# A change to a kernel

A Trainium2 kernel in raw Bass. Each change is traced through the code before it is run; then its result is given, and at the end why.

## The inputs

From the reference program:

~~~python
kernel_name = 'mk_metaformer_d1_conv_nhwc128_2ec4f1'
~~~

The reference program's inputs, by name, type and shape:

~~~text
x: float32 [4, 32, 128, 128]
L0_conv_key_w: float32 [1, 16, 16, 9, 2]
L0_conv_key_skip_w: float32 [1, 16]
L0_conv_key_skip_b: float32 [16]
L0_conv_query_w: float32 [1, 16, 16, 9, 2]
L0_conv_query_skip_w: float32 [1, 16]
L0_conv_query_skip_b: float32 [16]
L0_conv_value_w: float32 [1, 16, 16, 9, 2]
L0_conv_value_skip_w: float32 [1, 16]
L0_conv_value_skip_b: float32 [16]
L0_conv_proj_w: float32 [16, 1, 32, 17, 2]
L0_conv_proj_skip_w: float32 [16, 1]
L0_conv_proj_skip_b: float32 [1]
L0_conv_norm1_g: float32 [1]
L0_conv_norm1_b: float32 [1]
L0_conv_attn_norm_g: float32 [1]
L0_conv_attn_norm_b: float32 [1]
L0_conv_norm2_g: float32 [1]
L0_conv_norm2_b: float32 [1]
L0_conv_mixer_w1: float32 [1, 1, 32, 17, 2]
L0_conv_mixer_skip_w1: float32 [1, 1]
L0_conv_mixer_skip_b1: float32 [1]
L0_conv_mixer_norm_g1: float32 [1]
L0_conv_mixer_norm_b1: float32 [1]
L0_conv_mixer_w2: float32 [1, 1, 32, 17, 2]
L0_conv_mixer_skip_w2: float32 [1, 1]
L0_conv_mixer_skip_b2: float32 [1]
L0_conv_mixer_norm_g2: float32 [1]
L0_conv_mixer_norm_b2: float32 [1]
L0_conv_mixer_out_g: float32 [1]
L0_conv_mixer_out_b: float32 [1]
L0_ffn_W: float32 [128, 128]
L0_ffn_V: float32 [128, 128]
L0_ffn_gamma: float32 [128]
L0_ffn_beta: float32 [128]
~~~

## The kernel

This version passes the check below. Parts that the changes do not touch are left out, as marked.

~~~python
from contextlib import ExitStack
import numpy as np
import concourse.bass as bass
from concourse import mybir
F32 = mybir.dt.float32
I32 = mybir.dt.int32
ALU = mybir.AluOpType
ACT = mybir.ActivationFunctionType
AX = mybir.AxisListType
NT, H, W = 128, 128, 128
NB, TB = 4, 32
NH, HG = 16, 4
MH, MW = 32, 16
MODES = MW * 2 * MH
LH, LW = 16, 8
NF = 65
PIX = H * W
LN_C_EPS, EPS = 1e-6, 1e-5
XC = 8
XR = H // XC
LN_DVE, LN_POOL = 4, 6
G4 = NT // 4
P2_T = 12
P2_MOVE = 128
LN2_ACT = (4, 3)
LAG_P2, LAG_M2 = 5, 7
LAG_LN, LAG_TR, LAG_MV, LAG_W, LAG_WX, LAG_BN = 6, 7, 8, 9, 10, 12
STEPS, BURN = 16, 8
GUESS = 0.5
Q = H // STEPS
CHUNKS = TB * Q
GR = NB
TOL = 1e-5
FUNCS = [("c", 0), ("c", 32)] + [("c", k) for k in range(1, 32)] + [("s", k) for k in range(1, 33)]
COS = {k: i for i, (f, k) in enumerate(FUNCS) if f == "c"}
SIN = {k: i for i, (f, k) in enumerate(FUNCS) if f == "s"}
SCALARS = ["norm1_g", "attn_norm_g", "attn_norm_b", "norm2_g", "norm2_b", "mixer_norm_g1",
           "mixer_norm_b1", "mixer_norm_g2", "mixer_out_g", "mixer_out_b", "mixer_skip_w1",
           "mixer_skip_b1", "mixer_skip_w2"]
ROW_AT = {n: (i, 1) for i, n in enumerate(SCALARS)}
for _i, _n in enumerate(["query_skip_w", "key_skip_w", "value_skip_w", "proj_skip_w"]):
    ROW_AT[_n] = (len(SCALARS) + NH * _i, NH)
ROW_W = len(SCALARS) + 4 * NH
ROW_AT["mixer_w1"] = (ROW_W, MH * 17 * 2)
ROW_AT["mixer_w2"] = (ROW_W + MH * 17 * 2, MH * 17 * 2)
ROW_N = ROW_W + 2 * MH * 17 * 2
def constants():
    n = np.arange(128)
    def func(f, k):
        a = 2 * np.pi * n * k / 128
        return np.cos(a) if f == "c" else np.sin(a)
# ... lines 52 to 87 left out
CONST, CONST_AT = constants()
def metaformer(nc, t, out):
# ... lines 90 to 93 left out
    with ctx:
        def sb(name, shape, dt=F32):
            return ctx.enter_context(nc.sbuf_tensor(name, shape, dt))
        def sem(name):
            return ctx.enter_context(nc.semaphore(name))
        PS = ctx.enter_context(nc.psum_tensor("PS", [128, 8, 512], F32))
        CST = sb("CST", [128, CONST.shape[1]])
        def const(name):
            a, n = CONST_AT[name]
            return CST[:, a:a + n]
        ident, basis, gram_fn, edge_fn = const("ident"), const("basis"), const("gram"), const("edge")
        row_modes, col_modes, basis17 = const("row_modes"), const("col_modes"), const("basis17")
        def const_on(name, n):
            a = CONST_AT[name][0]
            return CST[:, a:a + n]
# ... lines 109 to 111 left out
        BIG2 = sb("BIG2", [128, PIX])
        BIG3 = sb("BIG3", [128, PIX])
        SML = sb("SML", [128, 2624])
        FLAG = sb("FLAG", [1, 1], I32)
        def flat(a):
            n = 1
            for k in a.shape:
                n *= k
            names = "abcde"[:len(a.shape)]
            v = a.rearrange(" ".join(names) + " -> (" + " ".join(names) + ")") if len(names) > 1 else a
            return v.unsqueeze(0)
# ... lines 123 to 125 left out
        x_w = BIG2[:, :].rearrange("w (h t) -> w h t", t=NT)
        a0 = BIG2[:, :].rearrange("h (t w) -> h t w", w=W)
        rx = BIG2[:, 0:4096].rearrange("f (j t) -> f j t", t=NT)
        u_re = BIG2[:, 4096:6144].rearrange("m (n t) -> m n t", t=NT)
        u_im = BIG2[:, 6144:8192].rearrange("m (n t) -> m n t", t=NT)
        u_p = BIG2[:, 8192:10240].rearrange("m (n t) -> m n t", t=NT)
        u_q = BIG2[:, 10240:12288].rearrange("m (n t) -> m n t", t=NT)
        wr = BIG2[:, 12288:16384].rearrange("p (g w v h) -> p g w v h", g=4, v=2, h=MH)
        row_var = BIG3[:, 2816:2944]
        vr = BIG3[:, 2944:3072]
        p1 = BIG3[:, 0:NF * NT].rearrange("h (f t) -> h f t", t=NT)
        wcp = BIG3[0:NH, 8320:8320 + 1088 + 3 * 288 + 2]
        w_proj = wcp[:, 0:1088].rearrange("n (h w v) -> n h w v", h=MH, v=2)
        w_val = wcp[:, 1088:1376].rearrange("n (h w v) -> n h w v", h=LH, v=2)
        w_key = wcp[:, 1376:1664].rearrange("n (h w v) -> n h w v", h=LH, v=2)
        w_qry = wcp[:, 1664:1952].rearrange("n (h w v) -> n h w v", h=LH, v=2)
        wy = BIG3[0:NH, 10276:11300].rearrange("n (w v h) -> n w v h", v=2, h=MH)
        wtmp = BIG3[0:NH, 11300:11812].rearrange("n (w h) -> n w h", h=MH)
        aqk = BIG3[:, 12352:12416].rearrange("m (k n) -> m k n", n=NH)
        mqk = BIG3[:, 12320:12352].rearrange("m (k n) -> m k n", n=NH)
        wqk = BIG3[:, 12288:12304]
        qk_c = BIG3[0:NH, 7600:8112].rearrange("n (k w h) -> n k w h", k=4, h=LH)
        mqt = BIG3[:, 11940:11956]
        xlow = BIG3[:, 11300:11556].rearrange("t (v w h) -> t v w h", v=2, w=LW)
        xlow_t = BIG3[:, 11556:11812].rearrange("m (v t) -> m v t", v=2)
        edge_t = BIG3[0:64, 11812:11940]
        pswv = BIG3[:, 12304:12320]
        PRM = BIG3[:, 12544:12544 + ROW_N]
        gf = BIG3[:, 12416:12544]
        row_sum = BIG3[:, 14800:15312].rearrange("w (k t) -> w k t", t=NT)
        edge_x = BIG3[:, 11956:12212].rearrange("w (k t) -> w k t", t=NT)
        t0 = BIG3[:, 14800:15824]
        prob_t = BIG3[:, 15824:16336].rearrange("p (g t) -> p g t", g=4)
        scr = BIG3[:, 0:512].rearrange("t (n s) -> t n s", s=TB)
# ... lines 160 to 166 left out
        g_c = BIG3[:, 2080:2112]
        smax = BIG3[:, 2112:2128]
        ssum = BIG3[:, 2128:2144]
        cx = BIG3[:, 2144:3168]
        sq_dump = BIG3[:, 0:1024]
        xrep = BIG3[:, 4096:8192].rearrange("p (b w v h) -> p b w v h", b=4, v=2, h=MH)
        def prod(n):
            hg, b = n // 4, n % 4
            v = BIG2[:, 4096 + 2048 * b:6144 + 2048 * b] if hg % 2 else (
                BIG2[:, 2048 * b:2048 * b + 2048] if b < 2 else BIG3[:, 4096 + 2048 * b:6144 + 2048 * b])
            return v.rearrange("p (a w v h) -> p a w v h", a=2, v=2, h=MH)
        zt = BIG3[0:64, 0:4096].rearrange("k (t p) -> k t p", p=32)
        ta1 = BIG3[:, 4096:8192].rearrange("k (g n) -> k g n", n=H)
        y_m = BIG3[:, 8192:9216]
        ma = BIG3[:, 9216:10240]
# ... lines 182 to 193 left out
        def wx(g):
            v = BIG3[:, :].rearrange("d (b h t) -> d b h t", b=NB, t=TB)
            return v[:, 4 * g // TB, :, 4 * g % TB:4 * g % TB + 4]
        ts = SML[:, 0:1024]
        ln_w = SML[:, 0:1024].rearrange("w (k n) -> w k n", k=2)
        start_a = SML[:, 0:1024].rearrange("d (q t) -> d q t", q=Q)
        start_b = SML[:, 1600:2624].rearrange("d (q t) -> d q t", q=Q)
# ... lines 201 to 217 left out
        def s(name):
            if name not in scn:
                scn[name] = len(scn)
                assert len(scn) <= 54
            return sc[:, scn[name]:scn[name] + 1]
        def prm(name):
            a, n = ROW_AT[name]
            return PRM[:, a:a + n]
        def modes(a):
            return a.rearrange("t (w v h) -> t w v h", v=2, h=MH)
        z3_1 = BIG3[:, 4096:5632].rearrange("t (w k h) -> t w k h", k=3, h=MH)
        z3_2 = BIG3[:, 9216:10752].rearrange("t (w k h) -> t w k h", k=3, h=MH)
        wy_rows = nc.dram_tensor("wy_rows", [NH, MODES], F32).ap()
        sems = {}
        def S(name):
            if name not in sems:
                sems[name] = sem(name)
            return sems[name]
        def bank(k):
            return PS[:, k, :]
        cx_ps = PS[:, 0:2, :].rearrange("t a n -> t (a n)")
        y_ps = PS[:, 2:4, :].rearrange("t a n -> t (a n)")
        modes_ps = PS[:, 4:6, :].rearrange("t a n -> t (a n)")
# ... lines 241 to 244 left out
        def four(x, n):
            u, j = n // 2, n % 2
            return x[:, 8 * u:8 * u + 8, :].rearrange("h (a j t) w -> h a j (t w)", a=2, j=2)[:, :, j, :]
        def four_at(n):
            t = 8 * (n // 2) + 2 * (n % 2)
            return [t, t + 1, t + 4, t + 5]
        def halves(k):
            return bank(k).rearrange("h (a x) -> h a x", a=2)
        def emptied(e, name, n):
            if (n + 1) // 2:
                e.wait_ge(S(name + "_act"), (n + 1) // 2)
            if n // 2:
                e.wait_ge(S(name + "_dve"), n // 2)
        def empty(e, name, n0, n1, move):
            act = e is scalar_engine
            for n in range(n0, n1):
                if (n % 2 == 0) == act:
                    e.wait_ge(S(name + "_filled"), n + 1)
                    move(e, n).then_inc(S(name + ("_act" if act else "_dve")), 1)
        def copy(e, o, i):
            return e.activation(o, i, ACT.Copy) if e is scalar_engine else e.tensor_copy(o, i)
        def move_col(e, n):
            return copy(e, x_w[:, 4 * n:4 * n + 4, :].rearrange("w h t -> w (h t)"), bank(n % 4))
        def move_p1(e, n):
            k = P1_N[n]
            return copy(e, p1[:, :, 7 * n:7 * n + k],
                        PS[:, n % 4, 0:NF * k].rearrange("h (t f) -> h f t", f=NF))
        def move_rx(e, n):
            return copy(e, rx[:, 4 * n:4 * n + 4, :].rearrange("f j t -> f (j t)"), bank(n % 4))
        def move_zt(base):
            return lambda e, n: copy(e, zt[:, :, 4 * n:4 * n + 4],
                                     PS[0:64, base + n % 4, :].rearrange("k (p t) -> k t p", p=4))
        def move_ta(ta, base):
            return lambda e, n: copy(e, ta[:, 4 * n:4 * n + 4, :].rearrange("k g n -> k (g n)"),
                                     bank(base + n % 4))
        def move_p2(e, n):
            k = P2_N[n]
            return copy(e, p2[:, :, P2_T * n:P2_T * n + k],
                        PS[:, 6 + n % 2, 0:33 * k].rearrange("w (t f) -> w f t", f=33))
        def move_lnw(e, n):
            return copy(e, ln_w[:, n % 2].rearrange("w (h t) -> w t h", t=4),
                        bank(n % 2).rearrange("w (t h) -> w t h", t=4))
        def at(states, g, j):
            return states[:, :, bass.ds(j, 1), TB * g:TB * g + TB]
        def start(g):
            return start_a[:, :, TB * g:TB * g + TB].unsqueeze(2)
        def sums(g, dj):
            return PS[:, g + GR * dj, 0:Q * TB].rearrange("d (q j t) -> d q j t", q=Q, t=TB)
# ... lines 293 to 313 left out
        def _(sp):
            sp.dma_start(ident, t["const"][:, 0:128]).then_inc(S("ident_in"), 16)
            for c in range(XC):
                rows = slice(XR * c, XR * c + XR)
                sp.dma_start(x_t[:, rows, :], x_tok[:, rows, :]).then_inc(S(f"x_in{c}"), 16)
            sp.dma_start(CST[:, 128:], t["const"][:, 128:]).then_inc(S("const_in"), 16)
            for name, (a, n) in ROW_AT.items():
                sp.dma_start(PRM[:, a:a + n], flat(t[name]).to_broadcast([128, n])).then_inc(S("prm"), 16)
            sp.dma_start(wcp[:, 0:1088], t["proj_w"].rearrange("n o h w v -> n (o h w v)")).then_inc(S("w_in"), 16)
            for name, a in (("value_w", 1088), ("key_w", 1376), ("query_w", 1664)):
                sp.dma_start(wcp[:, a:a + 288], t[name].rearrange("o n h w v -> n (o h w v)")).then_inc(S("w_in"), 16)
            sp.dma_start(wcp[:, 1952:1953], t["value_skip_w"].rearrange("o n -> n o")).then_inc(S("w_in"), 16)
            sp.dma_start(wcp[:, 1953:1954], t["proj_skip_w"]).then_inc(S("w_in"), 16)
            sp.dma_start(w_t, t["W"]).then_inc(S("w_in"), 16)
            sp.dma_start(v_t, t["V"]).then_inc(S("w_in"), 16)
            sp.dma_start(s("gamma"), t["gamma"].unsqueeze(1)).then_inc(S("w_in"), 16)
            sp.dma_start(s("beta"), t["beta"].unsqueeze(1)).then_inc(S("w_in"), 16)
            sp.wait_ge(S("wy"), 4)
            sp.dma_start(wy_rows, wy.rearrange("n w v h -> n (w v h)")).then_inc(S("wy_out"), 16)
            sp.wait_ge(S("wy_out"), 16)
            sp.wait_ge(S("p1_filled"), len(P1_N))
            sp.wait_ge(S("edge_x"), 1)
            for hg in range(NH // HG):
                for n in range(HG):
                    sp.dma_start(wr[TB * n:TB * n + TB, hg].rearrange("s w v h -> s (w v h)"),
                                 wy_rows[HG * hg + n:HG * hg + n + 1, :].to_broadcast([TB, MODES])).then_inc(S("rep"), 16)
            sp.wait_ge(S("ts"), 1)
            sp.wait_ge(S("rx_filled"), 8)
            for b in range(NB):
                for n in range(HG):
                    sp.dma_start(xrep[TB * n:TB * n + TB, b].rearrange("s w v h -> s (w v h)"),
                                 ts[TB * b:TB * b + TB, :]).then_inc(S("rep"), 16)
            sp.wait_ge(S("y_filled"), 1)
            for g in range(G4):
                if g >= 3:
                    sp.wait_ge(S("xa"), g - 2)
                sp.dma_start(stage[:, g % 3, :, :],
                             x_row[:, 4 * g:4 * g + 4, :]).then_inc(S(f"stage_in{g % 3}"), 16)
            for g in range(G4):
                sp.wait_ge(S("result"), g + 1)
                sp.dma_start(out_row[:, 4 * g:4 * g + 4, :],
                             a0[:, 4 * g:4 * g + 4, :]).then_inc(S("stored"), 16)
            sp.wait_ge(S("stored"), 16 * G4)
        SMALL_IN = 10
        @block.gpsimd
        def _(pool):
            seq = [0]
            def link(ins):
                seq[0] += 1
                ins.then_inc(S("pool_seq"), 1)
                pool.wait_ge(S("pool_seq"), seq[0])
# ... lines 365 to 375 left out
            last.then_inc(S("qk_c"), 1)
            def b(part, lo=None, w=MW):
                v = w_proj[:, :, 1:1 + w, part] if lo is None else w_proj[:, lo, 1:1 + w, part]
                return v.rearrange("n h w -> n w h")
            def a(part, k):
                return w_val[:, 8 * k:8 * k + 8, 1:9, part].rearrange("n h w -> n w h")
            for part in range(2):
                link(pool.tensor_scalar(wy[:, :, part, :], b(part), wv, None, ALU.mult))
            for k, lo in enumerate(lows):
                tk = wtmp[:, 0:LW, 8 * k:8 * k + 8]
                for part, (p, q, op) in ((0, (0, 0, ALU.add)), (0, (1, 1, ALU.subtract)),
                                      (1, (0, 1, ALU.add)), (1, (1, 0, ALU.add))):
                    o = wy[:, 0:LW, part, lo]
                    link(pool.tensor_tensor(tk, b(p, lo, LW), a(q, k), ALU.mult))
                    link(pool.tensor_tensor(o, o, tk, op))
                for part in range(2):
                    o = wy[:, 0:LW, part, lo]
                    link(pool.tensor_scalar(tk, a(part, k), ps, None, ALU.mult))
                    pool.tensor_tensor(o, o, tk, ALU.add).then_inc(S("wy"), 1)
                    pool.wait_ge(S("wy"), 2 * k + part + 1)
            pool.wait_ge(S("m_low"), 1)
            mb = mqk[:, 1, :].unsqueeze(2).to_broadcast([128, NH, NT])
            xb = [xlow_t[:, k, :].unsqueeze(1).to_broadcast([128, NH, NT]) for k in range(2)]
            pool.tensor_tensor(u_p, mb, xb[1], ALU.mult).then_inc(S("u_prod"), 1)
            pool.tensor_tensor(u_q, mb, xb[0], ALU.mult).then_inc(S("u_prod"), 1)
            for hg in range(NH // HG):
                if hg == 0:
                    pool.wait_ge(S("rep"), 16 * 32)
                    pool.wait_ge(S("g_filled"), 1)
                    pool.wait_ge(S("s_filled"), 1)
                if hg >= 2:
                    pool.wait_ge(S("prod_used"), hg - 1)
                pool.tensor_tensor(prod(4 * hg + 3)[:, 0, :, 1, :], xrep[:, 3, :, 1, :], wr[:, hg, :, 0, :],
                                   ALU.mult).then_inc(S("prod_pool"), 1)
                for b in range(NB):
                    pool.tensor_tensor(prod(4 * hg + b)[:, 1, :, 1, :], xrep[:, b, :, 0, :], wr[:, hg, :, 1, :],
                                       ALU.mult).then_inc(S("prod_pool"), 1)
            pool.wait_ge(S("kap"), 1)
            pool.wait_ge(S("a0"), 32)
            pool.wait_ge(S("mix_filled"), 32)
# ... lines 416 to 445 left out
        def _(pe):
            def mm(o, l, rhs, start=True, stop=True, **k):
                return pe.matmul(o, l, rhs, start=start, stop=stop, **k)
            def tr(o, i):
                n = i.partition_size() if callable(i.partition_size) else i.partition_size
                return pe.matmul(o, i, ident[0:n, 0:n], is_transpose=True, start=True, stop=True)
            def gram(n):
                emptied(pe, "col", n + 1)
                for h in range(4 * n, 4 * n + 4):
                    last = mm(PS[:, 7, 0:128], x_w[:, h, :], x_w[:, h, :], h == 0, h == H - 1)
                return last
# ... lines 457 to 497 left out
            for j in range(8):
                if j >= 4:
                    emptied(pe, "rx", j - 3)
                for half in range(2):
                    o = PS[64 * half:64 * half + 64, j % 4, :]
                    f = 32 * half + 4 * j
                    last = mm(o, gram_fn, p1[:, f:f + 4, :])
                last.then_inc(S("rx_filled"), 1)
                if j == 4:
                    pe.wait_ge(S("xlow"), 1)
                    tr(PS[:, 4, 0:128], xlow[:, 0, :, :])
                    tr(PS[:, 4, 128:256], xlow[:, 1, :, :]).then_inc(S("xlow_filled"), 1)
            emptied(pe, "rx", 8)
            pe.wait_ge(S("gf"), 1)
            for j in range(32):
                mm(PS[:, 7, 0:128], rx[:, j, :], rx[:, j, :], j == 0, False)
            pe.wait_ge(S("edge_t"), 1)
            mm(PS[:, 7, 0:128], edge_t, edge_t, False, True).then_inc(S("g_filled"), 1)
            pe.wait_ge(S("g_s"), 1)
            tr(PS[:, 6, 384:512], g_s).then_inc(S("g_t_filled"), 1)
            pe.wait_ge(S("u"), 1)
            for part, u in enumerate((u_re, u_im)):
                for b in range(NB):
                    tb = slice(TB * b, TB * b + TB)
                    last = mm(PS[tb, 5, :], xlow_t[:, part, tb], u[:, :, tb], part == 0, part == 1,
                              skip_group_check=True)
            last.then_inc(S("s_filled"), 1)
            def attend(hg):
                for a in range(2):
                    pe.wait_ge(S("prod_dve"), 8 * hg + 4 * a + 4)
                    pe.wait_ge(S("prod_pool"), 5 * hg + 4 * a + 1)
                    for k in range(2):
                        for b in range(NB):
                            tb = slice(TB * b, TB * b + TB)
                            rhs = prod(4 * hg + b)[:, a, 8 * k:8 * k + 8, :, :].rearrange("p w v h -> p (w v h)")
                            last = mm(PS[tb, 2 + k, :], prob_t[:, hg, tb], rhs, hg == 0 and a == 0,
                                      hg == 3 and a == 1, skip_group_check=True)
                return last
# ... lines 536 to 539 left out
            pe.wait_ge(S("prob_t"), 1)
            attend(0).then_inc(S("prod_used"), 1)
            pe.wait_ge(S("cbd"), 1)
            tr(PS[:, 6, 0:128], cbd).then_inc(S("c_filled"), 1)
            attend(1).then_inc(S("prod_used"), 1)
            pe.wait_ge(S("cft"), 1)
            tr(PS[:, 6, 128:256], cft)
            mm(PS[:, 6, 256:384], cft, gf).then_inc(S("k1_filled"), 1)
            for k in range(2):
                last = mm(bank(k), cft, t0[:, 512 * k:512 * k + 512])
# ... lines 550 to 555 left out
            def transposes(i, z3, n, zb):
                if n % 4 == 0:
                    pe.wait_ge(S(f"z3_{i}"), n // 4 + 1)
                for p in range(4 * n, 4 * n + 4):
                    part, w = p // 16, p % 16
                    last = tr(PS[0:64, zb + n % 4, 128 * (p % 4):128 * (p % 4) + 128], z3[:, w, 1 - part:3 - part, :])
                last.then_inc(S(f"zt{i}_filled"), 1)
            def rows(i, ta, tb):
                for n in range(8):
                    if n >= 4:
                        emptied(pe, f"ta{i}", n - 3)
                    for g in range(4 * n, 4 * n + 4):
                        last = mm(PS[:, tb + n % 4, 128 * (g % 4):128 * (g % 4) + 128],
                                  zt[:, 4 * g:4 * g + 4, :], fr[0:64, :])
                    last.then_inc(S(f"ta{i}_filled"), 1)
# ... lines 571 to 591 left out
            def pair(u, ta, banks, filled):
                for a in range(2):
                    for j in range(2):
                        rows = slice(64 * j, 64 * j + 64)
                        last = mm(PS[:, banks[j], 256 * a:256 * a + 256], ta[rows, 2 * u + a, :],
                                  block_w[rows, 256 * j:256 * j + 256])
                        if a:
                            last.then_inc(S(filled), 1)
# ... lines 600 to 629 left out
            def skip_factors(n):
                if n == 4:
                    pe.wait_ge(S("dg2"), 1)
                    mm(PS[:, 3, 128:256], ones, dg)
                    pe.wait_ge(S("z0"), 1)
                    tr(PS[0:64, 3, 256:384], z0).then_inc(S("z0t_filled"), 1)
                if n == 7:
                    pe.wait_ge(S("z0t"), 1)
                    mm(PS[:, 3, 384:512], fr[0:64, :], z0t).then_inc(S("g0_filled"), 1)
# ... lines 639 to 683 left out
            def judge(p):
                pe.wait_ge(S("gap"), 1)
                tr(PS[0:1, 0, 0:128], s("gap")).then_inc(S("gap_filled"), 1)
# ... lines 687 to 695 left out
        def _(act):
            def load_table(function):
                act.activation(sc[0:1, 59:60], ident[0:1, 0:1], function)
            roots = [0]
            def root(o, i):
                roots[0] += 1
                act.wait_ge(S("root_of"), roots[0])
                act.activation(o, i, ACT.Sqrt).then_inc(S("root"), 1)
# ... lines 704 to 715 left out
            act.activation(w_t, PS[:, 5, 0:128], ACT.Copy)
            act.activation(v_t, PS[:, 5, 128:256], ACT.Copy).then_inc(S("wt"), 1)
            root(s("s1"), s("rt"))
            act.wait_ge(S("s1"), 1)
            empty(act, "p1", 0, len(P1_N), move_p1)
            act.wait_ge(S("t0"), 1)
            act.activation(ts, modes_ps, ACT.Copy, scale=s("s1")).then_inc(S("ts"), 1)
            empty(act, "rx", 0, 8, move_rx)
            load_table(ACT.Exp)
            act.wait_ge(S("s_shift"), 1)
            act.activation(prob, scr, ACT.Exp).then_inc(S("s_exp"), 1)
            act.wait_ge(S("pt_filled"), 1)
            act.activation(prob_t.rearrange("p g t -> p (g t)"), bank(4), ACT.Copy).then_inc(S("prob_t"), 1)
            load_table(ACT.Sqrt)
            act.wait_ge(S("cx_filled"), 1)
            act.activation(cx, cx_ps, ACT.Copy).then_inc(S("cx"), 1)
            act.wait_ge(S("cx"), 1)
            act.activation(sq_dump, cx, ACT.Square, accum_out=s("p_cx")).then_inc(S("p_cx"), 1)
            act.wait_ge(S("ma"), 1)
            act.activation(ztmp, ma, ACT.Square, accum_out=s("p_ma")).then_inc(S("p_ma"), 1)
            root(s("al"), s("rt"))
            root(s("rm"), s("rt"))
# ... lines 738 to 811 left out
        def _(dve):
            seq = [0]
            def link(ins):
                seq[0] += 1
                ins.then_inc(S("dve_seq"), 1)
                dve.wait_ge(S("dve_seq"), seq[0])
            TT, TS, STT = dve.tensor_tensor, dve.tensor_scalar, dve.scalar_tensor_tensor
            roots = [0]
            def ask_root(i, eps):
                TS(s("rt"), i, eps, None, ALU.add).then_inc(S("root_of"), 1)
            def inv_root(o, i, eps, times=None):
                ask_root(i, eps)
                take_root(o, times)
            def take_root(o, times=None):
                roots[0] += 1
                dve.wait_ge(S("root"), roots[0])
                link(dve.reciprocal(o, o))
                if times is not None:
                    link(TT(o, o, times, ALU.mult))
            def ln_rows(c, src, rows):
                for row in rows:
                    last = dve.bn_stats(ln_st[:, c % 2, row, :], src[:, XR * c + row, :])
                return last
            def ln_moments(c, src, rows, eps, keep):
                st = ln_st[:, c % 2]
                link(ln_rows(c, src, rows))
                d, m, dd, v = ln_tmp[:, 4, :], ln_tmp[:, 2 + c % 2, :], ln_tmp[:, 5, :], ln_tmp[:, 6, :]
                TT(m, st[:, :, 1], st[:, :, 4], ALU.add)
                TT(v, st[:, :, 2], st[:, :, 5], ALU.add)
                link(TT(d, st[:, :, 1], st[:, :, 4], ALU.subtract))
                TS(v, v, 1.0 / W, None, ALU.mult)
                link(STT(dd, d, 0.25, d, ALU.mult, ALU.mult))
                keep = keep[:, XR * c:XR * c + XR] if keep is not None else d
                link(TT(keep, dd, v, ALU.add))
                TS(ln_tmp[:, c % 2, :], keep, eps, None, ALU.add).then_inc(S("root_of"), 1)
            def ln_coefs(c, done):
                roots[0] += 1
                dve.wait_ge(S("root"), roots[0])
                rs, b = ln_r[:, XR * c:XR * c + XR], ln_b[:, XR * c:XR * c + XR]
                link(dve.reciprocal(rs, rs))
                STT(b, ln_tmp[:, 2 + c % 2, :], -0.5, rs, ALU.mult, ALU.mult).then_inc(S(done), 1)
                dve.wait_ge(S(done), c + 1)
# ... lines 854 to 873 left out
            dve.wait_ge(S("gf_filled"), 1)
            dve.tensor_copy(gf, PS[:, 7, 0:NT]).then_inc(S("gf"), 1)
            dve.wait_ge(S("wt"), 1)
            wq, wk = prm("query_skip_w"), prm("key_skip_w")
# ... lines 878 to 884 left out
                link(TT(mqk[:, part, :], mqk[:, part, :], mqt, op))
            link(TT(mqk[:, 0, :], mqk[:, 0, :], wqk, ALU.subtract))
            link(TS(mqk[:, :, :], mqk[:, :, :], 128.0, None, ALU.mult))
            emptied(dve, "col", 32)
            for k in range(8):
                empty(dve, "p1", 2 * k, 2 * k + 2, move_p1)
                half = slice(64 * (k % 2), 64 * (k % 2) + 64)
# ... lines 892 to 894 left out
            TT(edge_x[:, 0, :], row_sum[:, 0, :], row_sum[:, 2, :], ALU.subtract)
            TT(edge_x[:, 1, :], row_sum[:, 1, :], row_sum[:, 3, :], ALU.subtract).then_inc(S("edge_x"), 1)
            empty(dve, "p1", 16, len(P1_N), move_p1)
            dve.wait_ge(S("modes_filled"), 1)
            dve.tensor_copy(t0, modes_ps).then_inc(S("t0"), 1)
            dve.wait_ge(S("ts"), 1)
            dve.wait_ge(S("wy"), 4)
            tsm = modes(ts)
            for k, lo in enumerate((slice(0, 8), slice(24, 32))):
                last = dve.tensor_copy(xlow[:, :, :, 8 * k:8 * k + 8],
                                       tsm[:, 0:LW, :, lo].rearrange("t w v h -> t v w h"))
            last.then_inc(S("xlow"), 1)
            empty(dve, "rx", 0, 4, move_rx)
            dve.wait_ge(S("xlow_filled"), 1)
            dve.tensor_copy(xlow_t.rearrange("m v t -> m (v t)"), PS[:, 4, 0:256]).then_inc(S("m_low"), 1)
            empty(dve, "rx", 4, 8, move_rx)
            dve.wait_ge(S("edge_t_filled"), 1)
            dve.tensor_copy(edge_t, PS[0:64, 6, 256:384]).then_inc(S("edge_t"), 1)
            dve.wait_ge(S("m_low"), 1)
            mb = mqk[:, 0, :].unsqueeze(2).to_broadcast([128, NH, NT])
            xb = [xlow_t[:, k, :].unsqueeze(1).to_broadcast([128, NH, NT]) for k in range(2)]
            TT(u_re, mb, xb[0], ALU.mult)
            link(TT(u_im, mb, xb[1], ALU.mult))
            dve.wait_ge(S("g_filled"), 1)
            TS(g_s, PS[:, 7, 0:NT], s("s1"), None, ALU.mult).then_inc(S("g_s"), 1)
            dve.wait_ge(S("u_prod"), 1)
            TT(u_re, u_re, u_p, ALU.subtract)
            dve.wait_ge(S("u_prod"), 2)
            TT(u_im, u_im, u_q, ALU.add).then_inc(S("u"), 1)
            dve.wait_ge(S("g_t_filled"), 1)
            dve.memset(cbd, 0.0)
            for b in range(NB):
# ... lines 927 to 930 left out
            link(TT(stmp, wqk.unsqueeze(2).to_broadcast([128, NH, TB]),
                    g_c.unsqueeze(1).to_broadcast([128, NH, TB]), ALU.mult))
            dve.wait_ge(S("s_filled"), 1)
            link(TT(scr, stmp, PS[:, 5, :].rearrange("t (n s) -> t n s", s=TB), ALU.add))
            link(dve.tensor_reduce(smax, scr, AX.X, ALU.max))
            TT(scr, scr, smax.unsqueeze(2).to_broadcast([128, NH, TB]), ALU.subtract).then_inc(S("s_shift"), 1)
            def product_re(hg, b):
                n = 1 if b == 3 else 2
                TT(prod(4 * hg + b)[:, 0, :, 0:n], xrep[:, b, :, 0:n],
                   wr[:, hg, :, 0:1, :].to_broadcast([128, MW, n, MH]), ALU.mult).then_inc(S("prod_dve"), 1)
            dve.wait_ge(S("rep"), 16 * 32)
            product_re(0, 0)
            dve.wait_ge(S("s_exp"), 1)
            link(dve.tensor_reduce(ssum, prob, AX.X, ALU.add))
            link(dve.reciprocal(ssum, ssum))
            TT(prob, prob, ssum.unsqueeze(2).to_broadcast([128, NH, TB]), ALU.mult).then_inc(S("prob"), 1)
            dve.wait_ge(S("prob"), 1)
            def products(hg, b0=0):
                if hg >= 2:
                    dve.wait_ge(S("prod_used"), hg - 1)
                for b in range(b0, NB):
                    product_re(hg, b)
                for b in range(NB):
                    STT(prod(4 * hg + b)[:, 1, :, 0, :], xrep[:, b, :, 1, :], -1.0, wr[:, hg, :, 1, :],
                        ALU.mult, ALU.mult).then_inc(S("prod_dve"), 1)
            products(0, 1)
            link(TT(stmp, prob, pswv.unsqueeze(2).to_broadcast([128, NH, TB]), ALU.mult))
            link(dve.tensor_reduce(c32, stmp.rearrange("t n s -> t s n"), AX.X, ALU.add))
# ... lines 959 to 963 left out
            dve.wait_ge(S("c_filled"), 1)
            STT(cft, PS[:, 6, 0:NT], s("s1"), ident, ALU.mult, ALU.add).then_inc(S("cft"), 1)
            dve.wait_ge(S("k1_filled"), 1)
            link(dve.tensor_copy(cf, PS[:, 6, 128:256]))
# ... lines 968 to 1133 left out
            def add_z(b, dj, j):
                STT(sums(b, dj), wx_step[:, b, :, bass.ds(j, 1), :], s("bs"), sums(b, dj),
                    ALU.mult, ALU.add).then_inc(S("vy_wx"), 1)
            def sweep(n, k0, j0):
                for dj in range(0 if j0 == 0 else 1, 2):
                    for g in range(GR):
                        dve.wait_ge(S("vy"), GR * (k0 + dj - 1) + g + 1)
                        add_z(g, dj, j0 + dj)
                with dve.Fori(1, (STEPS - j0) // 2) as i:
                    for dj in range(2):
                        for g in range(GR):
                            dve.wait_ge(S("vy"), i * (2 * GR) + (GR * (k0 + dj - 1) + g + 1))
                            add_z(g, dj, i * 2 + (j0 + dj))
            def starts(k):
                for g in range(GR):
                    dve.wait_ge(S("state"), k * GR + (g + 1 - GR))
                    a, b = TB * g, TB * g + TB
                    last = y_s[:, :, STEPS - 1, a:b]
                    dve.tensor_copy(start_a[:, 1:Q, a:b], last[:, 0:Q - 1, :])
                    dve.tensor_copy(start_a[:, 0, a + 1:b], last[:, Q - 1, 0:TB - 1]).then_inc(S("start"), 1)
# ... lines 1154 to 1175 left out
_NAMES = ["x", "L0_conv_key_w", "L0_conv_key_skip_w", "L0_conv_query_w", "L0_conv_query_skip_w",
# ... lines 1177 to 1182 left out
def kernel(**inputs):
# ... lines 1184 to 1187 left out
    for name in _NAMES + ["const"]:
        a = np.ascontiguousarray(CONST if name == "const" else inputs[name])
        arrays[f"in_{name}"] = a
        tensors[name.replace("L0_conv_", "").replace("L0_ffn_", "")] = nc.dram_tensor(
            f"in_{name}", a.shape, mybir.dt.from_np(a.dtype), kind="ExternalInput").ap()
    out = nc.dram_tensor("out_x", inputs["x"].shape, F32, kind="ExternalOutput").ap()
# ... lines 1194 to 1197 left out
~~~

## The check

Each version is built for the chip and then run in the instruction-level simulator with its race detector on. The run must end, and the outputs must be finite and agree with the reference within bounds. A version can fail by a data race, a semaphore race, a deadlock, NaN or inf, wrong values, a read of memory that it has not written, or a refusal by the build. The simulator fills memory that was never written with NaN and refuses most reads of bytes that still belong to an earlier tile.

## Change 1, to the kernel above

~~~diff
--- before.py
+++ after.py
@@ -24,6 +24,9 @@
 P2_MOVE = 128
 LN2_ACT = (4, 3)
 LAG_P2, LAG_M2 = 5, 7
+POOL_B = [(3, 4)] * 4
+PROD_POOL = sum(b - a for a, b in POOL_B)
+PROD_DVE = NH - PROD_POOL
 LAG_LN, LAG_TR, LAG_MV, LAG_W, LAG_WX, LAG_BN = 6, 7, 8, 9, 10, 12
 STEPS, BURN = 16, 8
 GUESS = 0.5
@@ -126,11 +129,11 @@
         x_w = BIG2[:, :].rearrange("w (h t) -> w h t", t=NT)
         a0 = BIG2[:, :].rearrange("h (t w) -> h t w", w=W)
         rx = BIG2[:, 0:4096].rearrange("f (j t) -> f j t", t=NT)
-        u_re = BIG2[:, 4096:6144].rearrange("m (n t) -> m n t", t=NT)
-        u_im = BIG2[:, 6144:8192].rearrange("m (n t) -> m n t", t=NT)
-        u_p = BIG2[:, 8192:10240].rearrange("m (n t) -> m n t", t=NT)
-        u_q = BIG2[:, 10240:12288].rearrange("m (n t) -> m n t", t=NT)
-        wr = BIG2[:, 12288:16384].rearrange("p (g w v h) -> p g w v h", g=4, v=2, h=MH)
+        u_rr = BIG2[:, 4096:6144].rearrange("m (n t) -> m n t", t=NT)
+        u_ri = BIG2[:, 6144:8192].rearrange("m (n t) -> m n t", t=NT)
+        u_ir = BIG2[:, 8192:10240].rearrange("m (n t) -> m n t", t=NT)
+        u_ii = BIG3[:, 2144:4192].rearrange("m (n t) -> m n t", t=NT)
+        wr = BIG2[:, 10240:16384].rearrange("p (g w k h) -> p g w k h", g=4, k=3, h=MH)
         row_var = BIG3[:, 2816:2944]
         vr = BIG3[:, 2944:3072]
         p1 = BIG3[:, 0:NF * NT].rearrange("h (f t) -> h f t", t=NT)
@@ -139,21 +142,22 @@
         w_val = wcp[:, 1088:1376].rearrange("n (h w v) -> n h w v", h=LH, v=2)
         w_key = wcp[:, 1376:1664].rearrange("n (h w v) -> n h w v", h=LH, v=2)
         w_qry = wcp[:, 1664:1952].rearrange("n (h w v) -> n h w v", h=LH, v=2)
-        wy = BIG3[0:NH, 10276:11300].rearrange("n (w v h) -> n w v h", v=2, h=MH)
-        wtmp = BIG3[0:NH, 11300:11812].rearrange("n (w h) -> n w h", h=MH)
+        wy = BIG3[0:NH, 10276:11812].rearrange("n (w k h) -> n w k h", k=3, h=MH)
+        wtmp = BIG3[0:NH, 15824:16336].rearrange("n (w h) -> n w h", h=MH)
         aqk = BIG3[:, 12352:12416].rearrange("m (k n) -> m k n", n=NH)
         mqk = BIG3[:, 12320:12352].rearrange("m (k n) -> m k n", n=NH)
         wqk = BIG3[:, 12288:12304]
         qk_c = BIG3[0:NH, 7600:8112].rearrange("n (k w h) -> n k w h", k=4, h=LH)
         mqt = BIG3[:, 11940:11956]
-        xlow = BIG3[:, 11300:11556].rearrange("t (v w h) -> t v w h", v=2, w=LW)
-        xlow_t = BIG3[:, 11556:11812].rearrange("m (v t) -> m v t", v=2)
-        edge_t = BIG3[0:64, 11812:11940]
+        mqn = BIG3[:, 11956:11972]
+        xlow = SML[:, 0:256].rearrange("t (v w h) -> t v w h", v=2, w=LW)
+        xlow_t = SML[:, 256:512].rearrange("m (v t) -> m v t", v=2)
+        edge_t = SML[0:64, 512:640]
         pswv = BIG3[:, 12304:12320]
         PRM = BIG3[:, 12544:12544 + ROW_N]
         gf = BIG3[:, 12416:12544]
         row_sum = BIG3[:, 14800:15312].rearrange("w (k t) -> w k t", t=NT)
-        edge_x = BIG3[:, 11956:12212].rearrange("w (k t) -> w k t", t=NT)
+        edge_x = BIG3[:, 11972:12228].rearrange("w (k t) -> w k t", t=NT)
         t0 = BIG3[:, 14800:15824]
         prob_t = BIG3[:, 15824:16336].rearrange("p (g t) -> p g t", g=4)
         scr = BIG3[:, 0:512].rearrange("t (n s) -> t n s", s=TB)
@@ -167,14 +171,13 @@
         g_c = BIG3[:, 2080:2112]
         smax = BIG3[:, 2112:2128]
         ssum = BIG3[:, 2128:2144]
-        cx = BIG3[:, 2144:3168]
+        cx = BIG3[:, 14800:15824]
         sq_dump = BIG3[:, 0:1024]
-        xrep = BIG3[:, 4096:8192].rearrange("p (b w v h) -> p b w v h", b=4, v=2, h=MH)
+        xrep = BIG3[:, 4192:10336].rearrange("p (b w k h) -> p b w k h", b=4, k=3, h=MH)
+        PROD_AT = [(BIG2, 0), (BIG2, 1536), (BIG3, 10336), (BIG3, 2144)] + [(BIG2, 4096 + 1536 * b) for b in range(4)]
         def prod(n):
-            hg, b = n // 4, n % 4
-            v = BIG2[:, 4096 + 2048 * b:6144 + 2048 * b] if hg % 2 else (
-                BIG2[:, 2048 * b:2048 * b + 2048] if b < 2 else BIG3[:, 4096 + 2048 * b:6144 + 2048 * b])
-            return v.rearrange("p (a w v h) -> p a w v h", a=2, v=2, h=MH)
+            tile, a = PROD_AT[n % 8]
+            return tile[:, a:a + 1536].rearrange("p (w k h) -> p w k h", k=3, h=MH)
         zt = BIG3[0:64, 0:4096].rearrange("k (t p) -> k t p", p=32)
         ta1 = BIG3[:, 4096:8192].rearrange("k (g n) -> k g n", n=H)
         y_m = BIG3[:, 8192:9216]
@@ -194,7 +197,7 @@
         def wx(g):
             v = BIG3[:, :].rearrange("d (b h t) -> d b h t", b=NB, t=TB)
             return v[:, 4 * g // TB, :, 4 * g % TB:4 * g % TB + 4]
-        ts = SML[:, 0:1024]
+        ts = BIG3[:, 10336:11872].rearrange("t (w k h) -> t w k h", k=3, h=MH)
         ln_w = SML[:, 0:1024].rearrange("w (k n) -> w k n", k=2)
         start_a = SML[:, 0:1024].rearrange("d (q t) -> d q t", q=Q)
         start_b = SML[:, 1600:2624].rearrange("d (q t) -> d q t", q=Q)
@@ -227,7 +230,7 @@
             return a.rearrange("t (w v h) -> t w v h", v=2, h=MH)
         z3_1 = BIG3[:, 4096:5632].rearrange("t (w k h) -> t w k h", k=3, h=MH)
         z3_2 = BIG3[:, 9216:10752].rearrange("t (w k h) -> t w k h", k=3, h=MH)
-        wy_rows = nc.dram_tensor("wy_rows", [NH, MODES], F32).ap()
+        wy_rows = nc.dram_tensor("wy_rows", [NH, 3 * MW * MH], F32).ap()
         sems = {}
         def S(name):
             if name not in sems:
@@ -328,22 +331,22 @@
             sp.dma_start(v_t, t["V"]).then_inc(S("w_in"), 16)
             sp.dma_start(s("gamma"), t["gamma"].unsqueeze(1)).then_inc(S("w_in"), 16)
             sp.dma_start(s("beta"), t["beta"].unsqueeze(1)).then_inc(S("w_in"), 16)
-            sp.wait_ge(S("wy"), 4)
-            sp.dma_start(wy_rows, wy.rearrange("n w v h -> n (w v h)")).then_inc(S("wy_out"), 16)
+            sp.wait_ge(S("wy3"), 2)
+            sp.dma_start(wy_rows, wy.rearrange("n w k h -> n (w k h)")).then_inc(S("wy_out"), 16)
             sp.wait_ge(S("wy_out"), 16)
             sp.wait_ge(S("p1_filled"), len(P1_N))
             sp.wait_ge(S("edge_x"), 1)
             for hg in range(NH // HG):
                 for n in range(HG):
-                    sp.dma_start(wr[TB * n:TB * n + TB, hg].rearrange("s w v h -> s (w v h)"),
-                                 wy_rows[HG * hg + n:HG * hg + n + 1, :].to_broadcast([TB, MODES])).then_inc(S("rep"), 16)
-            sp.wait_ge(S("ts"), 1)
+                    sp.dma_start(wr[TB * n:TB * n + TB, hg].rearrange("s w k h -> s (w k h)"),
+                                 wy_rows[HG * hg + n:HG * hg + n + 1, :].to_broadcast([TB, 3 * MW * MH])).then_inc(S("rep"), 16)
+            sp.wait_ge(S("ts"), 3)
             sp.wait_ge(S("rx_filled"), 8)
             for b in range(NB):
                 for n in range(HG):
-                    sp.dma_start(xrep[TB * n:TB * n + TB, b].rearrange("s w v h -> s (w v h)"),
-                                 ts[TB * b:TB * b + TB, :]).then_inc(S("rep"), 16)
-            sp.wait_ge(S("y_filled"), 1)
+                    sp.dma_start(xrep[TB * n:TB * n + TB, b].rearrange("s w k h -> s (w k h)"),
+                                 ts[TB * b:TB * b + TB].rearrange("t w k h -> t (w k h)")).then_inc(S("rep"), 16)
+            sp.wait_ge(S("ma"), 1)
             for g in range(G4):
                 if g >= 3:
                     sp.wait_ge(S("xa"), g - 2)
@@ -380,36 +383,34 @@
             def a(part, k):
                 return w_val[:, 8 * k:8 * k + 8, 1:9, part].rearrange("n h w -> n w h")
             for part in range(2):
-                link(pool.tensor_scalar(wy[:, :, part, :], b(part), wv, None, ALU.mult))
+                link(pool.tensor_scalar(wy[:, :, 1 + part, :], b(part), wv, None, ALU.mult))
             for k, lo in enumerate(lows):
                 tk = wtmp[:, 0:LW, 8 * k:8 * k + 8]
                 for part, (p, q, op) in ((0, (0, 0, ALU.add)), (0, (1, 1, ALU.subtract)),
                                       (1, (0, 1, ALU.add)), (1, (1, 0, ALU.add))):
-                    o = wy[:, 0:LW, part, lo]
+                    o = wy[:, 0:LW, 1 + part, lo]
                     link(pool.tensor_tensor(tk, b(p, lo, LW), a(q, k), ALU.mult))
                     link(pool.tensor_tensor(o, o, tk, op))
                 for part in range(2):
-                    o = wy[:, 0:LW, part, lo]
+                    o = wy[:, 0:LW, 1 + part, lo]
                     link(pool.tensor_scalar(tk, a(part, k), ps, None, ALU.mult))
                     pool.tensor_tensor(o, o, tk, ALU.add).then_inc(S("wy"), 1)
                     pool.wait_ge(S("wy"), 2 * k + part + 1)
+            wy_re, wy_im = wy[:, :, 1, :], wy[:, :, 2, :]
+            link(pool.tensor_tensor(wy[:, :, 0, :], wy_re, wy_im, ALU.add))
+            pool.tensor_scalar(wy[:, :, 0, :], wy[:, :, 0, :], -1.0, None, ALU.mult).then_inc(S("wy3"), 1)
+            pool.tensor_tensor(wy_im, wy_im, wy_re, ALU.subtract).then_inc(S("wy3"), 1)
             pool.wait_ge(S("m_low"), 1)
-            mb = mqk[:, 1, :].unsqueeze(2).to_broadcast([128, NH, NT])
-            xb = [xlow_t[:, k, :].unsqueeze(1).to_broadcast([128, NH, NT]) for k in range(2)]
-            pool.tensor_tensor(u_p, mb, xb[1], ALU.mult).then_inc(S("u_prod"), 1)
-            pool.tensor_tensor(u_q, mb, xb[0], ALU.mult).then_inc(S("u_prod"), 1)
+            pool.tensor_tensor(u_ir, mqk[:, 1, :].unsqueeze(2).to_broadcast([128, NH, NT]),
+                               xlow_t[:, 0, :].unsqueeze(1).to_broadcast([128, NH, NT]), ALU.mult).then_inc(S("u_pool"), 1)
+            pool.wait_ge(S("rep"), 16 * 32)
+            pool.wait_ge(S("g_filled"), 1)
+            pool.wait_ge(S("s_filled"), 1)
             for hg in range(NH // HG):
-                if hg == 0:
-                    pool.wait_ge(S("rep"), 16 * 32)
-                    pool.wait_ge(S("g_filled"), 1)
-                    pool.wait_ge(S("s_filled"), 1)
                 if hg >= 2:
                     pool.wait_ge(S("prod_used"), hg - 1)
-                pool.tensor_tensor(prod(4 * hg + 3)[:, 0, :, 1, :], xrep[:, 3, :, 1, :], wr[:, hg, :, 0, :],
-                                   ALU.mult).then_inc(S("prod_pool"), 1)
-                for b in range(NB):
-                    pool.tensor_tensor(prod(4 * hg + b)[:, 1, :, 1, :], xrep[:, b, :, 0, :], wr[:, hg, :, 1, :],
-                                       ALU.mult).then_inc(S("prod_pool"), 1)
+                for b in range(*POOL_B[hg]):
+                    pool.tensor_tensor(prod(4 * hg + b), xrep[:, b], wr[:, hg], ALU.mult).then_inc(S("prod_pool"), 1)
             pool.wait_ge(S("kap"), 1)
             pool.wait_ge(S("a0"), 32)
             pool.wait_ge(S("mix_filled"), 32)
@@ -515,21 +516,24 @@
             mm(PS[:, 7, 0:128], edge_t, edge_t, False, True).then_inc(S("g_filled"), 1)
             pe.wait_ge(S("g_s"), 1)
             tr(PS[:, 6, 384:512], g_s).then_inc(S("g_t_filled"), 1)
-            pe.wait_ge(S("u"), 1)
-            for part, u in enumerate((u_re, u_im)):
+            pe.wait_ge(S("u_dve"), 2)
+            pe.wait_ge(S("u_pool"), 1)
+            pe.wait_ge(S("u_act"), 1)
+            for n, (part, u) in enumerate(((0, u_rr), (1, u_ri), (1, u_ir), (0, u_ii))):
                 for b in range(NB):
                     tb = slice(TB * b, TB * b + TB)
-                    last = mm(PS[tb, 5, :], xlow_t[:, part, tb], u[:, :, tb], part == 0, part == 1,
+                    last = mm(PS[tb, 5, :], xlow_t[:, part, tb], u[:, :, tb], n == 0, n == 3,
                               skip_group_check=True)
             last.then_inc(S("s_filled"), 1)
             def attend(hg):
+                pe.wait_ge(S("prod_pool"), sum(b - a for a, b in POOL_B[:hg + 1]))
+                pe.wait_ge(S("prod_dve"), 4 * (hg + 1) - sum(b - a for a, b in POOL_B[:hg + 1]))
                 for a in range(2):
-                    pe.wait_ge(S("prod_dve"), 8 * hg + 4 * a + 4)
-                    pe.wait_ge(S("prod_pool"), 5 * hg + 4 * a + 1)
                     for k in range(2):
                         for b in range(NB):
                             tb = slice(TB * b, TB * b + TB)
-                            rhs = prod(4 * hg + b)[:, a, 8 * k:8 * k + 8, :, :].rearrange("p w v h -> p (w v h)")
+                            v = prod(4 * hg + b)[:, 8 * k:8 * k + 8]
+                            rhs = v[:, :, 0::2, :] if a else v[:, :, 1:2, :].to_broadcast([128, 8, 2, MH])
                             last = mm(PS[tb, 2 + k, :], prob_t[:, hg, tb], rhs, hg == 0 and a == 0,
                                       hg == 3 and a == 1, skip_group_check=True)
                 return last
@@ -719,8 +723,16 @@
             act.wait_ge(S("s1"), 1)
             empty(act, "p1", 0, len(P1_N), move_p1)
             act.wait_ge(S("t0"), 1)
-            act.activation(ts, modes_ps, ACT.Copy, scale=s("s1")).then_inc(S("ts"), 1)
+            act.wait_ge(S("wy_out"), 16)
+            for part in range(2):
+                act.activation(ts[:, :, 2 - 2 * part, :], modes(modes_ps)[:, :, part, :], ACT.Copy,
+                               scale=s("s1")).then_inc(S("ts"), 1)
             empty(act, "rx", 0, 8, move_rx)
+            act.wait_ge(S("m_low"), 1)
+            act.wait_ge(S("rx_filled"), 8)
+            for n in range(NH):
+                last = act.activation(u_ii[:, n, :], xlow_t[:, 1, :], ACT.Copy, scale=mqn[:, n:n + 1])
+            last.then_inc(S("u_act"), 1)
             load_table(ACT.Exp)
             act.wait_ge(S("s_shift"), 1)
             act.activation(prob, scr, ACT.Exp).then_inc(S("s_exp"), 1)
@@ -885,6 +897,7 @@
                 link(TT(mqk[:, part, :], mqk[:, part, :], mqt, op))
             link(TT(mqk[:, 0, :], mqk[:, 0, :], wqk, ALU.subtract))
             link(TS(mqk[:, :, :], mqk[:, :, :], 128.0, None, ALU.mult))
+            link(TS(mqn, mqk[:, 1, :], -1.0, None, ALU.mult))
             emptied(dve, "col", 32)
             for k in range(8):
                 empty(dve, "p1", 2 * k, 2 * k + 2, move_p1)
@@ -897,13 +910,12 @@
             empty(dve, "p1", 16, len(P1_N), move_p1)
             dve.wait_ge(S("modes_filled"), 1)
             dve.tensor_copy(t0, modes_ps).then_inc(S("t0"), 1)
-            dve.wait_ge(S("ts"), 1)
-            dve.wait_ge(S("wy"), 4)
-            tsm = modes(ts)
-            for k, lo in enumerate((slice(0, 8), slice(24, 32))):
-                last = dve.tensor_copy(xlow[:, :, :, 8 * k:8 * k + 8],
-                                       tsm[:, 0:LW, :, lo].rearrange("t w v h -> t v w h"))
+            dve.wait_ge(S("ts"), 2)
+            for part in range(2):
+                for k, lo in enumerate((slice(0, 8), slice(24, 32))):
+                    last = dve.tensor_copy(xlow[:, part, :, 8 * k:8 * k + 8], ts[:, 0:LW, 2 - 2 * part, lo])
             last.then_inc(S("xlow"), 1)
+            TT(ts[:, :, 1, :], ts[:, :, 0, :], ts[:, :, 2, :], ALU.add).then_inc(S("ts"), 1)
             empty(dve, "rx", 0, 4, move_rx)
             dve.wait_ge(S("xlow_filled"), 1)
             dve.tensor_copy(xlow_t.rearrange("m v t -> m (v t)"), PS[:, 4, 0:256]).then_inc(S("m_low"), 1)
@@ -913,14 +925,10 @@
             dve.wait_ge(S("m_low"), 1)
             mb = mqk[:, 0, :].unsqueeze(2).to_broadcast([128, NH, NT])
             xb = [xlow_t[:, k, :].unsqueeze(1).to_broadcast([128, NH, NT]) for k in range(2)]
-            TT(u_re, mb, xb[0], ALU.mult)
-            link(TT(u_im, mb, xb[1], ALU.mult))
+            TT(u_rr, mb, xb[0], ALU.mult).then_inc(S("u_dve"), 1)
+            TT(u_ri, mb, xb[1], ALU.mult).then_inc(S("u_dve"), 1)
             dve.wait_ge(S("g_filled"), 1)
             TS(g_s, PS[:, 7, 0:NT], s("s1"), None, ALU.mult).then_inc(S("g_s"), 1)
-            dve.wait_ge(S("u_prod"), 1)
-            TT(u_re, u_re, u_p, ALU.subtract)
-            dve.wait_ge(S("u_prod"), 2)
-            TT(u_im, u_im, u_q, ALU.add).then_inc(S("u"), 1)
             dve.wait_ge(S("g_t_filled"), 1)
             dve.memset(cbd, 0.0)
             for b in range(NB):
@@ -934,25 +942,18 @@
             link(TT(scr, stmp, PS[:, 5, :].rearrange("t (n s) -> t n s", s=TB), ALU.add))
             link(dve.tensor_reduce(smax, scr, AX.X, ALU.max))
             TT(scr, scr, smax.unsqueeze(2).to_broadcast([128, NH, TB]), ALU.subtract).then_inc(S("s_shift"), 1)
-            def product_re(hg, b):
-                n = 1 if b == 3 else 2
-                TT(prod(4 * hg + b)[:, 0, :, 0:n], xrep[:, b, :, 0:n],
-                   wr[:, hg, :, 0:1, :].to_broadcast([128, MW, n, MH]), ALU.mult).then_inc(S("prod_dve"), 1)
+            def products(hg, b0=0, b1=None):
+                if hg >= 2:
+                    dve.wait_ge(S("prod_used"), hg - 1)
+                for b in range(b0, POOL_B[hg][0] if b1 is None else b1):
+                    TT(prod(4 * hg + b), xrep[:, b], wr[:, hg], ALU.mult).then_inc(S("prod_dve"), 1)
             dve.wait_ge(S("rep"), 16 * 32)
-            product_re(0, 0)
+            products(0, 0, 1)
             dve.wait_ge(S("s_exp"), 1)
             link(dve.tensor_reduce(ssum, prob, AX.X, ALU.add))
             link(dve.reciprocal(ssum, ssum))
             TT(prob, prob, ssum.unsqueeze(2).to_broadcast([128, NH, TB]), ALU.mult).then_inc(S("prob"), 1)
             dve.wait_ge(S("prob"), 1)
-            def products(hg, b0=0):
-                if hg >= 2:
-                    dve.wait_ge(S("prod_used"), hg - 1)
-                for b in range(b0, NB):
-                    product_re(hg, b)
-                for b in range(NB):
-                    STT(prod(4 * hg + b)[:, 1, :, 0, :], xrep[:, b, :, 1, :], -1.0, wr[:, hg, :, 1, :],
-                        ALU.mult, ALU.mult).then_inc(S("prod_dve"), 1)
             products(0, 1)
             link(TT(stmp, prob, pswv.unsqueeze(2).to_broadcast([128, NH, TB]), ALU.mult))
             link(dve.tensor_reduce(c32, stmp.rearrange("t n s -> t s n"), AX.X, ALU.add))
~~~

### Trace

1. The hunks in order.
   - Constants: `POOL_B`, `PROD_POOL`, `PROD_DVE` are added.
   - BIG2: `u_rr`, `u_ri`, `u_ir` at 4096, 6144, 8192, and `wr` grows to 10240:16384 with k=3. `u_ii` sits in BIG3 2144:4192.
   - BIG3 and SML: `wy` 10276:11812; `wtmp` to 15824:16336; `mqn` 11956:11972; `edge_x` to 11972:12228; `xlow`, `xlow_t`, `edge_t` to SML 0:640; `cx` to 14800:15824; `xrep` 4192:10336; `PROD_AT` gives eight slots of 1536; `ts` to BIG3 10336:11872.
   - DRAM and SP: `wy_rows` is 1536 wide; the waits become `wy3` 2, `ts` 3, and `ma` in place of `y_filled`.
   - Pool: `wy` parts move to k=1,2, a combination follows (`wy3`), then `u_ir` and whole products.
   - PE: score matmuls in four terms; `attend` reads k=1 broadcast, then `0::2`.
   - ACT: two `ts` writes, sixteen `u_ii` writes. DVE: `mqn`, `xlow`, the `ts` sum, fewer `u` operations, whole products.

2. Is the algebra right? Pool leaves wy0 = -(re+im), wy1 = re, wy2 = im-re. ACT writes `ts[:, :, 2 - 2 * part, :]`, so k=2 is re and k=0 is im; DVE writes k=1 = re+im. The products are p0 = -xi(wr+wi), p1 = wr(xr+xi), p2 = xr(wi-wr). p1+p0 is the real part and p1+p2 the imaginary part. `attend` with a=0 sends p1 to both v, and a=1 sends `0::2`, that is p0 and p2. Each rhs has 8*2*32 = 512 columns, one bank. The values agree.

3. Scores: the old sum is x0(m0x0 - m1x1) + x1(m0x1 + m1x0). The new terms are part 0 with m0x0, part 1 with m0x1, part 1 with m1x0, part 0 with x1 times `mqn` = -m1. Starts occur at n=0 only, once for each quadrant of bank 5, and the Trainium skill's PSUM page states that groups in different quadrants of one bank are independent. Same result.

4. Does Pool's in-place combination race? `link(... wy[:, :, 0, :], wy_re, wy_im, ALU.add)` waits `pool_seq`, so its output and its reads are finished. The `tensor_scalar` then touches k=0 only, and the last subtraction reads k=1,2 and writes k=2. The earlier `wy` adds were waited one by one. `wy3` reaches 2 only when both are done, so SP's store is covered.

5. Can `ts` land on `wy` while the store reads it? The ranges overlap in 10336:11812. ACT has `act.wait_ge(S("wy_out"), 16)` before its writes. `t0` is also waited, so DVE's PSUM read of banks 4 and 5 precedes ACT's. DVE waits `ts` 2, which only ACT's two increments can meet, since DVE's own follows. SP's wait of 3 needs all three.

6. Can the new wait close a cycle? ACT needs `wy_out`, SP needs `wy3`, and Pool's printed weight work before it needs nothing printed from `ts`. PE at j=4 needs `xlow`, which needs `ts` 2, which ACT issues before its rx moves. ACT then needs `m_low` and `rx_filled` 8. DVE gives `m_low` after `xlow_filled`, and its rx moves 5 and 7 do not await ACT. PE's score matmuls need `u_dve`, `u_pool`, `u_act`; DVE issues both `u_dve` increments before waiting `g_filled`. All of these progress.

7. `u_ii` in BIG3 2144:4192 overlays `p1` 0:8320. ACT waits `rx_filled` 8, the last PE read of `p1`. `ssum` ends at 2144, so it borders without overlap. `mqn` is linked on DVE well before `m_low`, which ACT waits. Scale takes a [128,1] fp32 operand, legal per the ScalarE page of the Trainium skill.

8. `xrep` 4192:10336 overlays `p1`, `wcp` (8320:10274) and the first 60 columns of `wy`. SP waits `rx_filled` 8; Pool's `wcp` reads precede `wy3`; the `wy` read ended at `wy_out`. `wr` 10240:16384 overlays `x_w`; SP waits `p1_filled` and `edge_x`, as it does for the upper part.
   `rep` counts 16+16 transfers, so 512 means every one is complete.

9. Product slots. n=0,1 lie in BIG2 0:3072 over `rx`: DVE waited `g_filled`, as does Pool. n=2 lies in BIG3 10336:11872, exactly `ts`: DVE waits `rep` 512, so the copies out of `ts` are complete. n=3 lies in 2144:3680 over `u_ii`: Pool waits `s_filled`, after which PE has read it. n=4..7 cover BIG2 4096:10240 over `u_rr`, `u_ri`, `u_ir`, behind `s_filled` on both writers (DVE waits it before `scr`).
   For hg=2, slots 0..3 are reused after `prod_used` 1; for hg=3, after 2.

10. Counts in `attend`: hg=0 wants pool 1, dve 3; hg=1 wants 2 and 6; hg=3 wants 4 and 12. DVE's printed `products(0, 0, 1)` gives 1 and `products(0, 1)` gives b=1,2, so 3. The later calls are left out, but each default call supplies 3. Both waits apply before either pass of a, since a whole product is one instruction.

11. Moved scratch. `wtmp` 15824:16336 meets `prob_t`; ACT writes that long after `wy_out`, hence after Pool's last `wtmp` use. Its earlier tenants, if any, are in left-out lines; `t0` ends at 15824 and PRM at 14797. `xlow` in SML follows `ts` 2, hence `t0`, the point after which ACT formerly overwrote SML 0:1024. DVE's removed `wy` wait protected `xlow` over the old `wtmp`, an overlap that no longer exists. `edge_x` 11972:12228 stays short of `wqk` at 12288 and above `mqn`.

12. `cx` now lies on `t0`. PE reads `t0` for banks 0 and 1, ACT writes `cx` after `cx_filled`, and the increment itself is in a left-out line; its name and position after those matmuls fit. Any further reader of `t0` would also be left out.
   ACT still reads `cx` for its Square. If `stage` covers these bytes, SP's new `ma` wait must imply that `p_cx` was seen by DVE. The definition of `stage` and the DVE lines around `ma` are left out, so this stays undecided. The shift from `y_filled` to `ma` suggests that the loads into `stage` are held until `cx` has served DVE.

13. Operand rules: Pool touches no PSUM in the new lines; ACT reads `modes_ps` and writes SBUF; each DVE two-input operation starts at partition 0 on both inputs, so no quadrant mismatch arises. The 0-step broadcast is a form already used on `wr`.

14. Weighing: no printed line fails. The riskiest new access is `prod(2)` over `ts`, closed by `dve.wait_ge(S("rep"), 16 * 32)`. The residual doubt is a race over `cx` and `stage` in left-out lines. The forecast is a pass.

Verdict before the run: it passes the check (chance of passing: 79 in 100).

### Result

The version passed the check. It also gave the right result on a Trainium2 chip.

## Why change 1 passed

A near version failed with a data race:

~~~text
RaceCondition: Single-core race (core 0)
WRITE(BIG3) without proper synchronization with prior op READ(BIG3) which is PE instruction #441, but this WRITE is only synchronized with PE instructions through #440.
Prior Instruction I-1257 :  PE Matmult wait:S[rx_dve]>=2 out=[dt.float32@PS_set+1536:[[4096, 64], [1, 512]]] in=[dt.float32@BIG3_set+3584:[[16384, 128], [1, 512]], dt.float32@CST_set+193:[[1416, 128], [1, 64]]] start_tensor_calc=True stop_tensor_calc=True tile_size=(128, 64) tile_position=(0, 0) 
[cut]
~~~

From that version to this one:

~~~diff
--- before.py
+++ after.py
@@ -730,4 +730,5 @@
             empty(act, "rx", 0, 8, move_rx)
             act.wait_ge(S("m_low"), 1)
+            act.wait_ge(S("rx_filled"), 8)
             for n in range(NH):
                 last = act.activation(u_ii[:, n, :], xlow_t[:, 1, :], ACT.Copy, scale=mqn[:, n:n + 1])
~~~

The fragile point is `u_ii`, in BIG3 2144:4192, inside `p1` (BIG3 0:8320), which PE still reads in the `rx` loop. ACT writes `u_ii` right after `empty(act, "rx", 0, 8, move_rx)`. ACT moves only even n, so its last wait there is `rx_filled` 7, covering j=0 to 6. `m_low` comes from DVE after `xlow_filled`, which PE raises at j=4, so it covers nothing later.

At j=7 the first half has f=28 and reads columns 3584:4096, all inside `u_ii`. The line `act.wait_ge(S("rx_filled"), 8)` holds ACT until j=7 is complete; its second half, f=60, reads 7680:8192 and does not meet `u_ii`.

The near version lacks exactly that line. Its message names a PE Matmult reading `BIG3_set+3584`, 512 columns, into `PS_set+1536` (bank 3, j=7) with `S[rx_dve]>=2`. The write is synchronized only through #440, which fits j=6, and #441 is j=7's first matmul. The message does not print the writer, but the only line that differs is the wait just before ACT's `u_ii` loop, and with it the race is gone, so that loop is the writer.

The rule is the message's and the code's: a write over bytes another engine reads must be ordered after that read completes.

The trace in hindsight. Step 7 decided it: it tied `u_ii` over `p1` to `rx_filled` 8, though step 14 named `prod(2)` as riskiest. Step 6 is false where it says DVE's "rx moves 5 and 7 do not await ACT": move 5 needs `rx_filled` 6, and PE's j=5 needs ACT's move 0; move 7 needs j=7, which needs ACT's moves 0 and 2. No cycle follows, because those moves precede ACT's waits for `m_low` and `rx_filled` 8; ACT's other new wait, for `wy_out`, comes before them but does not depend on the rx loop.

Step 12 rested on left-out lines about `cx` and `stage`, and its reading of the `ma` wait was a guess. Step 10 assumed the unseen later `products` calls. The result settles both doubts in the passing direction.

To carry over. When a new buffer is laid over one that another engine is still reading in a loop, find the last trip that reads those bytes and check that the writer's waits reach it. An alternating-engine helper may stop one trip short, as ACT's even-only moves do here.
